# Two-layer graph network with top-scoring attention and neighbour aggregation

A Trainium2 kernel in Tile, and a series of changes to it. Each change is traced through the code, then its result is given.

With N = 4096 and `KT` = 32 row blocks of 128 nodes, `sparse_path` first projects keys and values, builds neighbour lists of at most `LIST` entries and orders the nodes in `perm`. A software-pipelined loop over `i` then gathers keys and values with GpSimd indirect DMAs, scores them on VectorE, projects on TensorE through PSUM tiles of tags `q` and `pm`, copies on ScalarE, and scatters layer-1 rows into `G_d` while `R` keeps each row's own part. A last section sums the first `DENSE` blocks with masked matmuls over the N node rows of `G_d`, gathers neighbours for the other blocks, and scatters finished rows to `out`. Tile tracks the data dependencies and the slot releases, and both later sections are under `tc.manual_schedule()`, which keeps the written order on each engine. A flag computed from the lists sends inputs that do not fit to `general_path`.

## The inputs

The reference program's inputs, by name, type and shape:

~~~text
x: float32 [4096, 512]
adj: int32 [4096, 4096]
L0_gnn_WQ: float32 [512, 512]
L0_gnn_WK: float32 [512, 512]
L0_gnn_WV: float32 [512, 512]
L0_gnn_we: float32 [1, 64]
L0_gnn_be: float32 [1]
L1_gnn_W_self: float32 [512, 512]
L1_gnn_b_self: float32 [512]
L1_gnn_W_nb: float32 [512, 512]
L1_gnn_b_nb: float32 [512]
L1_gnn_W_comb: float32 [1024, 512]
L1_gnn_b_comb: float32 [512]
~~~

## The kernel

This version passes the check below. Parts that the changes do not touch are left out, as marked.

~~~python
from contextlib import ExitStack
import concourse.bass as bass
import concourse.tile as tile
from concourse import mybir
from concourse.bass import ds, ts
from concourse.masks import make_identity
from concourse._compat import with_exitstack
F32 = mybir.dt.float32
BF16 = mybir.dt.bfloat16
I32 = mybir.dt.int32
AF = mybir.ActivationFunctionType
ALU = mybir.AluOpType
AX = mybir.AxisListType
PSUM = bass.MemoryType.PSUM
DRAM = bass.MemoryType.DRAM
P = 128
D = 512
NC = D // P
H = 8
HD = D // H
EPS = 1e-5
NEG = -1.0e30
FLOOR = -1.0e29
TIE = -(2.0**-25)
def layernorm(nc, pool, x, xn, n):
    st = pool.tile([P, n, 6], F32, tag="ln_st", name="ln_st")
    mv = pool.tile([P, n, 2], F32, tag="ln_mv", name="ln_mv")
# ... lines 28 to 30 left out
    v = pool.tile([P, n], F32, tag="ln_v", name="ln_v")
    nc.vector.tensor_scalar(v, mv[:, :, 1], EPS, None, ALU.add)
    s = pool.tile([P, n], F32, tag="ln_s", name="ln_s")
    nc.scalar.activation(s, v, AF.Sqrt)
    r = pool.tile([P, n], F32, tag="ln_r", name="ln_r")
    nc.vector.reciprocal(r, s)
    c = pool.tile([P, n], F32, tag="ln_c", name="ln_c")
# ... lines 38 to 45 left out
def split3(nc, pool, src, d1, d2, d3, shape):
    nc.scalar.copy(d1, src)
    r = pool.tile(shape, F32, tag="split_r", name="split_r")
    nc.vector.tensor_tensor(r, src, d1, ALU.subtract)
    nc.scalar.copy(d2, r)
    nc.vector.tensor_tensor(d3, r, d2, ALU.subtract)
# ... lines 52 to 69 left out
):
    nc = tc.nc
    N = x.shape[0]
    KT = N // P
    TB = 4
    NB = KT // TB
    CH = 512
    NCH = N // CH
    HALF = N // 2
    G8 = 8
    NG = KT // G8
    GPH = NG // 2
    QCH = 1024
    dram = ctx.enter_context(tc.tile_pool(name="dram", bufs=1, space=DRAM))
    qT_d = dram.tile([2, KT, P, 2, P], F32, tag="qT_d", name="qT_d")
    kT_d = dram.tile([2, P, N], F32, tag="kT_d", name="kT_d")
    vS_d = dram.tile([P, KT, 4, 3, HD], BF16, tag="vS_d", name="vS_d")
    mT_d = dram.tile([KT, P, KT, P], BF16, tag="mT_d", name="mT_d")
    x1_d = dram.tile([N, D], F32, tag="x1_d", name="x1_d")
    cpool = ctx.enter_context(tc.tile_pool(name="const", bufs=1))
    ident = cpool.tile([P, P], F32, tag="ident", name="ident")
    make_identity(nc, ident)
    identb = cpool.tile([P, P], BF16, tag="identb", name="identb")
    nc.vector.tensor_copy(identb, ident)
    deg = cpool.tile([P, KT, N // QCH], F32, tag="deg", name="deg")
    with ExitStack() as l0:
        rpool = l0.enter_context(tc.tile_pool(name="resident", bufs=1))
        kT = rpool.tile([P, 2, N], F32, tag="kT", name="kT")
        vS = rpool.tile([P, KT, 4, 3, HD], BF16, tag="vS", name="vS")
        e_all = rpool.tile([P, KT, H], F32, tag="e_all", name="e_all")
        with ExitStack() as pa:
            wp = pa.enter_context(tc.tile_pool(name="w", bufs=1))
            ap = pa.enter_context(tc.tile_pool(name="a", bufs=2))
            pst = pa.enter_context(tc.tile_pool(name="pst", bufs=2, space=PSUM))
            psm = pa.enter_context(tc.tile_pool(name="psm", bufs=4, space=PSUM))
            pse = pa.enter_context(tc.tile_pool(name="pse", bufs=1, space=PSUM))
            def load_x(b):
                xt = ap.tile([P, TB, D], F32, tag="xt", name="xt")
                nc.sync.dma_start(
                    xt, x[ds(b * TB * P, TB * P), :].rearrange("(t p) f -> p t f", p=P)
                )
                return xt
            nxt = load_x(0)
            ws = []
            for name, w in (("wq", wqT), ("wk", wkT), ("wv", wvT)):
                t = wp.tile([P, NC, D], F32, tag=name, name=name)
# ... lines 116 to 118 left out
            web = wp.tile([P, 2], F32, tag="web", name="web")
# ... lines 120 to 124 left out
            beb = wp.tile([P, 1], F32, tag="beb", name="beb")
            nc.gpsimd.dma_start(beb, be.rearrange("(o d) -> o d", o=1).to_broadcast([P, 1]))
            for b in range(NB):
# ... lines 128 to 130 left out
                xn = ap.tile([P, TB, D], F32, tag="xn", name="xn")
                layernorm(nc, ap, xt, xn, TB)
                hT = ap.tile([P, NC, TB * P], F32, tag="hT", name="hT")
                for t in range(TB):
                    pt = pst.tile([P, NC, P], F32, tag="pt", name="pt")
# ... lines 136 to 138 left out
                qst = ap.tile([P, NC, TB * P], F32, tag="qst", name="qst")
                kst = ap.tile([P, 2, TB * P], F32, tag="kst", name="kst")
                for w_s, isq in ((wq_s, True), (wk_s, False)):
                    for e in range(NC):
                        pm = psm.tile([P, TB * P], F32, tag="pm", name="pm")
# ... lines 144 to 165 left out
                vst = ap.tile([P, TB, 4, 3, HD], BF16, tag="vst", name="vst")
                for t in range(TB):
                    pm = psm.tile([P, H, HD], F32, tag="pm", name="pv")
# ... lines 169 to 183 left out
                    pe = pse.tile([P, H], F32, tag="pe", name="pe")
# ... lines 185 to 196 left out
        with ExitStack() as pb:
            bp = pb.enter_context(tc.tile_pool(name="b", bufs=2))
            b3 = pb.enter_context(tc.tile_pool(name="b3", bufs=3))
            ps_s = pb.enter_context(tc.tile_pool(name="ps_s", bufs=2, space=PSUM))
            ps_t = pb.enter_context(tc.tile_pool(name="ps_t", bufs=2, space=PSUM))
            ps_a = pb.enter_context(tc.tile_pool(name="ps_a", bufs=2, space=PSUM))
            def load_tile(g, qt):
                qT = bp.tile([P, 2, P], F32, tag="qT", name="qT")
                nc.sync.dma_start(qT, qT_d[g, qt])
                xg = bp.tile([P, 2 * P], F32, tag="xg", name="xg")
                nc.sync.dma_start(xg, x[ts(qt, P), ts(g, 2 * P)])
                am = bp.tile([P, N], BF16, tag="am", name="am")
                for j in range(N // QCH):
                    at = b3.tile([P, QCH], I32, tag="adj", name="adj")
# ... lines 211 to 215 left out
            def mask_out(qt, am):
                for j in range(N // QCH):
                    mk = bp.tile([P, QCH], BF16, tag="mk", name="mk")
# ... lines 219 to 222 left out
                    pt = ps_t.tile([P, G8, P], BF16, tag="pt", name="ptm")
                    for i in range(G8):
                        nc.tensor.transpose(pt[:, i, :], mk[:, ts(i, P)], identb)
                    mT = bp.tile([P, G8, P], BF16, tag="mT", name="mT")
                    nc.scalar.copy(mT, pt)
                    nc.gpsimd.dma_start(mT_d[qt, :, ts(j, G8), :], mT)
            def compare(u, s, hf):
                S, m = u["S"][s], u["m"][s]
                hd = b3.tile([P, HALF], BF16, tag="hd", name="hd")
                nc.vector.tensor_scalar(
                    hd, S[:, ts(hf, HALF)], m[:, 1:2], TIE, ALU.subtract, ALU.is_ge
                )
                u["hd"][s, hf] = hd
            def scores(u, j):
                g, qt, pr = u["at"]
                for s in range(2):
                    pss = ps_s.tile([P, CH], F32, tag=f"ps{s}", name=f"ps{s}")
# ... lines 240 to 269 left out
            def transposed(u, k):
                s, gi = divmod(k, NG)
                hd = u["hd"][s, gi // GPH]
                pt = ps_t.tile([P, G8, P], BF16, tag="pt", name="pt")
                for i in range(G8):
                    nc.tensor.transpose(
                        pt[:, i, :], hd[:, ts((gi % GPH) * G8 + i, P)], identb
                    )
                hT = b3.tile([P, G8, P], BF16, tag="hdT", name="hdT")
                if k % 2 == 0:
                    nc.scalar.copy(hT, pt)
                else:
                    nc.vector.tensor_copy(hT, pt)
                return hT
            def values(u, k, hT):
                g, qt, pr = u["at"]
                s, gi = divmod(k, NG)
                if gi == 0:
                    u["av"] = ps_a.tile([P, 3 * HD], F32, tag="av", name="av")
# ... lines 289 to 297 left out
                if gi == NG - 1:
# ... lines 299 to 304 left out
                    if pr == 1 and s == 1:
                        xo = bp.tile([P, 2 * P], F32, tag="xo", name="xo")
# ... lines 307 to 313 left out
            NK = 2 * NG
            for ti in range(len(tiles) + 1):
                for pr in range(2):
                    u = None
                    if ti < len(tiles):
                        g, qt = tiles[ti]
                        if pr == 0:
                            qT, xg, am = loaded
                            o = bp.tile([P, 2 * P], F32, tag="o", name="o")
                        if g == 1 and qt == 0:
                            nc.sync.dma_start(kT[:, pr, :], kT_d[pr])
                        u = {
                            "at": (g, qt, pr), "qT": qT, "xg": xg, "am": am, "o": o,
                            "S": [b3.tile([P, N], F32, tag="S", name="S") for _ in range(2)],
                            "m": [b3.tile([P, 2], F32, tag=f"m{s}", name=f"m{s}") for s in range(2)],
# ... lines 329 to 364 left out
    with ExitStack() as l1:
        rp = l1.enter_context(tc.tile_pool(name="l1res", bufs=1))
        rdeg = rp.tile([P, KT], F32, tag="rdeg", name="rdeg")
# ... lines 368 to 370 left out
        Gs = rp.tile([P, KT, 3, D], BF16, tag="Gs", name="Gs")
        R = rp.tile([P, KT, D], F32, tag="R", name="R")
        with ExitStack() as pf:
            fp = pf.enter_context(tc.tile_pool(name="fold", bufs=1))
            pst = pf.enter_context(tc.tile_pool(name="pst1", bufs=2, space=PSUM))
            psm = pf.enter_context(tc.tile_pool(name="psm1", bufs=4, space=PSUM))
            wS = fp.tile([P, NC, D], F32, tag="wS", name="wS")
            wN = fp.tile([P, NC, D], F32, tag="wN", name="wN")
            bb = fp.tile([P, D], F32, tag="bb", name="bb")
            nc.sync.dma_start(bb, bcomb.rearrange("(o d) -> o d", o=1).to_broadcast([P, D]))
            with tc.tile_pool(name="foldtmp", bufs=1) as ft:
                for k, (wT, bias, dst) in enumerate(((wselfT, bself, wS), (wnbT, bnb, wN))):
                    wt = ft.tile([P, NC, D], F32, tag="wt", name="wt")
                    nc.sync.dma_start(wt, wT.rearrange("(c p) f -> p c f", p=P))
                    wc = ft.tile([P, NC, D], F32, tag="wc", name="wc")
                    nc.sync.dma_start(wc, wcomb[ts(k, D), :].rearrange("(c p) f -> p c f", p=P))
                    bc = ft.tile([P, NC], F32, tag="bc", name="bc")
                    nc.sync.dma_start(bc, bias.rearrange("(c p) -> p c", p=P))
                    bw = ft.tile([P, NC, P], F32, tag="bw", name="bw")
                    for c in range(NC):
                        nc.vector.tensor_copy(bw[:, c, :], bc[:, c : c + 1].to_broadcast([P, P]))
                    for i in range(NC):
                        pm = psm.tile([P, D], F32, tag="pm", name="pmw")
# ... lines 394 to 399 left out
                    pm = psm.tile([P, D], F32, tag="pm", name="pmb")
# ... lines 401 to 405 left out
            fq = pf.enter_context(tc.tile_pool(name="f2", bufs=2))
            for qt in range(KT):
                xt = fq.tile([P, 1, D], F32, tag="xt", name="xt1")
                nc.sync.dma_start(xt[:, 0, :], x1_d[ts(qt, P), :])
                xn = fq.tile([P, 1, D], F32, tag="xn", name="xn1")
                layernorm(nc, fq, xt, xn, 1)
                pt = pst.tile([P, NC, P], F32, tag="pt", name="pt1")
                for c in range(NC):
                    nc.tensor.transpose(pt[:, c, :], xn[:, 0, ts(c, P)], ident)
                hT = fq.tile([P, NC, P], F32, tag="hT", name="hT1")
                nc.scalar.activation(hT, pt, AF.Relu)
                pg = psm.tile([P, D], F32, tag="pm", name="pg")
                pr_ = psm.tile([P, D], F32, tag="pm", name="pr")
# ... lines 419 to 425 left out
        with ExitStack() as pc:
            cp = pc.enter_context(tc.tile_pool(name="c", bufs=3))
            psc = pc.enter_context(tc.tile_pool(name="psc", bufs=2, space=PSUM))
            for qt in range(KT):
                mT = cp.tile([P, KT, P], BF16, tag="mT1", name="mT1")
                nc.sync.dma_start(mT, mT_d[qt])
                x1 = cp.tile([P, D], F32, tag="x1", name="x1")
                nc.sync.dma_start(x1, x1_d[ts(qt, P), :])
                pa_ = psc.tile([P, D], F32, tag="agg", name="agg")
# ... lines 435 to 440 left out
                y = cp.tile([P, D], F32, tag="y", name="y")
# ... lines 442 to 446 left out
SEG = 256
NPL = 4096 // SEG
LIST = 24
LEV = 4
BINS = 32
META = 64
M_PEN = LIST
M_DEG = 2 * LIST
M_LN = M_DEG + 1
M_RD = M_LN + 2
ROW = D + META
M_X = ROW
ROWX = ROW + D
CAPS = (24, 15, 14, 13, 12, 12, 12, 11, 11, 11, 10, 10, 10, 10, 9, 9,
        9, 9, 9, 8, 8, 8, 8, 8, 7, 7, 7, 7, 6, 6, 6, 5)
GRP = 4
GMAX = 6
DENSE = 8
MAGIC = 0x5F3759DF
def stats_of(nc, pool, x, mv):
    st = pool.tile([P, 6], F32, tag="st_s", name="st_s")
    nc.vector.bn_stats(st, x)
    nc.vector.bn_aggr(mv, st)
def newton(nc, pool, v, r, n, steps):
    c = pool.tile([P, n], F32, tag="nw_c", name="nw_c")
    for _ in range(steps):
        nc.vector.tensor_tensor(c, r, r, ALU.mult)
        nc.vector.tensor_tensor(c, c, v, ALU.mult)
        nc.vector.tensor_scalar(c, c, -0.5, 1.5, ALU.mult, ALU.add)
        nc.vector.tensor_tensor(r, r, c, ALU.mult)
# ... lines 477 to 479 left out
):
    nc = tc.nc
    N = x.shape[0]
    KT = N // P
    TB = 2
    NB = KT // TB
    dram = ctx.enter_context(tc.tile_pool(name="sdram", bufs=1, space=DRAM))
    K_d = dram.tile([N + P, ROWX], F32, tag="K_d", name="K_d")
    V_d = dram.tile([N * H, HD], F32, tag="V_d", name="V_d")
    G_d = dram.tile([N + P, D], F32, tag="G_d", name="G_d")
    W_d = dram.tile([N, SEG], F32, tag="W_d", name="W_d")
    X1_d = dram.tile([N, D], F32, tag="X1_d", name="X1_d")
    cp = ctx.enter_context(tc.tile_pool(name="sconst", bufs=1))
    ident = cp.tile([P, P], F32, tag="sid", name="sid")
    make_identity(nc, ident)
    identb = cp.tile([P, P], BF16, tag="sidb", name="sidb")
    nc.vector.tensor_copy(identb, ident)
    beb = cp.tile([P, 1], F32, tag="sbe", name="sbe")
    nc.gpsimd.dma_start(beb, be.rearrange("(o d) -> o d", o=1).to_broadcast([P, 1]))
    hio = cp.tile([P, H], F32, tag="hio", name="hio")
    nc.gpsimd.iota(hio, [[1, H]], base=0, channel_multiplier=0, allow_small_or_imprecise_dtypes=True)
    ones = cp.tile([P, P], F32, tag="s1", name="s1")
    nc.vector.memset(ones, 1.0)
    flags = cp.tile([P, KT], F32, tag="flags", name="flags")
    nc.vector.memset(flags, 0.0)
    nfl = [0]
    def flag_col():
        nfl[0] += 1
        return flags[:, nfl[0] - 1 : nfl[0]]
    perm = cp.tile([P, KT], I32, tag="perm", name="perm")
    sidx = cp.tile([P, KT, LIST], I32, tag="sidx", name="sidx")
    smeta = cp.tile([P, KT, 8], F32, tag="smeta", name="smeta")
    cnts = cp.tile([P, KT], F32, tag="cnts", name="cnts")
    wN = cp.tile([P, NC, D], F32, tag="swN", name="swN")
    bb = cp.tile([P, D], F32, tag="sbb", name="sbb")
    wp = ctx.enter_context(tc.tile_pool(name="sw", bufs=1))
    hT = wp.tile([P, KT, NC, P], F32, tag="hT_R", name="hTall")
    ws = {}
    def load_w(name, w, tag):
        t = wp.tile([P, NC, D], F32, tag=tag, name=name)
        nc.sync.dma_start(t, w.rearrange("(c p) f -> p c f", p=P))
        ws[name] = t
    V_w = V_d.rearrange("(n h) d -> n (h d)", h=H)
    def project(dst, h, w):
        for c in range(NC):
            nc.tensor.matmul(dst, h[:, c, :], w[:, c, :], start=(c == 0), stop=(c == NC - 1))
    def values(t, ps, pool, eng):
        pv = ps.tile([P, D], F32, tag="pm", name="pv")
        project(pv, hT[:, t], ws["wv"])
        vs = pool.tile([P, D], F32, tag="gs", name="vs")
        nc.scalar.activation(vs, pv, AF.Copy, scale=1.0 / H)
        eng.dma_start(V_w[ts(t, P), :], vs)
    EARLY_V = 22
    with ExitStack() as pa:
        lp = pa.enter_context(tc.tile_pool(name="sl", bufs=1))
        li = pa.enter_context(ExitStack())
        ap = li.enter_context(tc.tile_pool(name="sa", bufs=2))
        a3 = li.enter_context(tc.tile_pool(name="sa3", bufs=3))
        pst = pa.enter_context(tc.tile_pool(name="spst", bufs=2, space=PSUM))
        psm = pa.enter_context(tc.tile_pool(name="spsm", bufs=3, space=PSUM))
        psw = pa.enter_context(tc.tile_pool(name="spsw", bufs=2, space=PSUM))
        XB = 4
        def load_x(b):
            xt = ap.tile([P, XB, D], F32, tag="xt", name="xt")
            nc.sync.dma_start(
                xt, x[ds(b * XB * P, XB * P), :].rearrange("(t p) f -> p t f", p=P)
            )
            return xt
        def load_adj(t):
            halves = []
            for j in range(2):
                at = a3.tile([P, N // 2], I32, tag="adjt", name="adjt")
# ... lines 552 to 558 left out
            )
            return halves
        nxt = load_x(0)
        load_w("wk", wkT, "w_a")
        nc.sync.dma_start(bb, bcomb.rearrange("(o d) -> o d", o=1).to_broadcast([P, D]))
        bcs = []
        for k, bias in enumerate((bself, bnb)):
            bcs.append(cp.tile([P, NC], F32, tag=f"bc{k}", name="bc"))
            nc.sync.dma_start(bcs[k], bias.rearrange("(c p) -> p c", p=P))
        zero = lp.tile([P, D], F32, tag="s0", name="s0")
        nc.vector.memset(zero, 0.0)
        for c in range(0, ROWX, D):
            w = min(D, ROWX - c)
            nc.gpsimd.dma_start(K_d[N : N + P, c : c + w], zero[:, 0:w])
        nc.gpsimd.dma_start(G_d[N : N + P, :], zero)
        web = lp.tile([P, H, HD], F32, tag="swe", name="swe")
        for h in range(H):
            nc.gpsimd.dma_start(web[:, h, :], we.to_broadcast([P, HD]))
        planes = lp.tile([P, NPL, P], BF16, tag="planes", name="planes")
        for s in range(NPL):
            nc.gpsimd.tensor_scalar(planes[:, s, :], ident, float(2 ** (s + 8)), None, ALU.mult)
        jrow = lp.tile([P, SEG], BF16, tag="jrow", name="jrow")
        nc.gpsimd.iota(jrow, [[1, SEG]], base=0, channel_multiplier=0, allow_small_or_imprecise_dtypes=True)
        tri = lp.tile([P, P], BF16, tag="tri", name="tri")
# ... lines 583 to 587 left out
        onesb = lp.tile([P, P], BF16, tag="onesb", name="onesb")
        nc.vector.memset(onesb, 1.0)
        binv = lp.tile([P, BINS, KT], F32, tag="binv", name="binv")
# ... lines 591 to 594 left out
        pio = lp.tile([P, P], F32, tag="pio", name="pio")
        nc.gpsimd.iota(pio, [[1, P]], base=0, channel_multiplier=0, allow_small_or_imprecise_dtypes=True)
        pcol = lp.tile([P, 1], F32, tag="pcol", name="pcol")
        nc.gpsimd.iota(pcol, [[0, 1]], base=0, channel_multiplier=1, allow_small_or_imprecise_dtypes=True)
        sgb = lp.tile([P, 1], F32, tag="sgb", name="sgb")
        nc.vector.memset(sgb, -200.0)
        dg = lp.tile([P, KT], I32, tag="dg", name="dg")
# ... lines 602 to 604 left out
        selfs = lp.tile([P, KT], F32, tag="selfs", name="selfs")
        nc.gpsimd.tensor_scalar(selfs, dg, 0.0, None, ALU.is_gt)
        slot0 = lp.tile([P, KT], F32, tag="slot0", name="slot0")
# ... lines 608 to 612 left out
        top = lp.tile([P, KT, LIST], F32, tag="top", name="top")
        meta = lp.tile([P, KT, META], F32, tag="meta", name="meta")
        nc.gpsimd.memset(meta, 0.0)
        deg = meta[:, :, M_DEG]
        def words(t, at):
            pw = psw.tile([P, SEG], F32, tag="pw", name="pw")
            nc.tensor.matmul(pw, identb, jrow, start=True, stop=False)
            for j in range(2):
                mk = ap.tile([P, N // 2], BF16, tag="mkt", name="mkt")
# ... lines 622 to 630 left out
            return pw
        def top24(dst, src, w1, w2):
            nc.vector.max(dst[:, 0:8], src)
            nc.vector.match_replace(w1, dst[:, 0:8], src, 0.0)
            nc.vector.max(dst[:, 8:16], w1)
            nc.vector.match_replace(w2, dst[:, 8:16], w1, 0.0)
            nc.vector.max(dst[:, 16:24], w2)
        def words_top(t, pw):
            ww = ap.tile([P, SEG], F32, tag="ww", name="ww")
            nc.scalar.copy(ww, pw)
            nc.gpsimd.dma_start(W_d[ts(t, P), :], ww)
            w1 = ap.tile([P, SEG], F32, tag="w1", name="w1")
            w2 = ap.tile([P, SEG], F32, tag="w2", name="w2")
            top24(top[:, t, :], pw, w1, w2)
        BATCHES = (0, 10, 20, 28, KT)
        NBM = 10
        def decode(t0, n):
            W = n * LIST
            src = top[:, t0 : t0 + n, :].rearrange("p t l -> p (t l)")
            nc.vector.tensor_reduce(flag_col(), top[:, t0 : t0 + n, LIST - 1], AX.X, ALU.max)
            wi = lp.tile([P, NBM * LIST], I32, tag="d_wi", name="d_wi")[:, :W]
            nc.vector.tensor_copy(wi, src)
            ji = lp.tile([P, NBM * LIST], I32, tag="d_ji", name="d_ji")[:, :W]
            nc.vector.tensor_scalar(ji, wi, SEG - 1, None, ALU.bitwise_and)
            jf = lp.tile([P, NBM * LIST], F32, tag="d_jf", name="d_jf")[:, :W]
            nc.vector.tensor_scalar(jf, ji, float(1 - 127 * SEG), None, ALU.add)
            nc.vector.tensor_scalar(wi, wi, 8, None, ALU.logical_shift_right)
            wf = lp.tile([P, NBM * LIST], F32, tag="d_wf", name="d_wf")[:, :W]
            nc.vector.tensor_copy(wf, wi)
            cand = lp.tile([P, NBM, LEV, LIST], F32, tag="d_cand", name="d_cand")[:, :n]
            eb = lp.tile([P, NBM * LIST], I32, tag="d_eb", name="d_eb")[:, :W]
            pb = lp.tile([P, NBM * LIST], I32, tag="d_pb", name="d_pb")[:, :W]
# ... lines 663 to 675 left out
            lf = lp.tile([P, NBM, LIST], F32, tag="d_lf", name="d_lf")[:, :n]
            w1 = lp.tile([P, LEV * LIST], F32, tag="d_w1", name="d_w1")
            w2 = lp.tile([P, LEV * LIST], F32, tag="d_w2", name="d_w2")
# ... lines 679 to 685 left out
            z = lp.tile([P, NBM, LIST], F32, tag="d_z", name="d_z")[:, :n]
# ... lines 687 to 707 left out
        for t in range(KT):
            b, i = divmod(t, XB)
            if i == 0:
# ... lines 711 to 713 left out
                mv = ap.tile([P, XB, 2], F32, tag="mv", name="mv")
                for k in range(XB):
                    stats_of(nc, ap, xt[:, k, :], mv[:, k, :])
                v = ap.tile([P, XB], F32, tag="rs_v", name="rs_v")
                nc.vector.tensor_scalar(v, mv[:, :, 1], EPS, None, ALU.add)
                g = ap.tile([P, XB], I32, tag="rs_h", name="rs_h")
                nc.vector.tensor_scalar(g, v.bitcast(I32), 1, None, ALU.logical_shift_right)
                rs = ap.tile([P, XB], F32, tag="rs_r", name="rs_r")
# ... lines 722 to 730 left out
            hn = ap.tile([P, D], F32, tag="hn", name="hn")
# ... lines 732 to 742 left out
            pt = pst.tile([P, NC, P], F32, tag="pt", name="pt")
# ... lines 744 to 746 left out
            pk = psm.tile([P, D], F32, tag="pm", name="pk")
            project(pk, hT[:, t], ws["wk"])
            ks = ap.tile([P, D], F32, tag="ks", name="ks")
# ... lines 750 to 763 left out
        fo = pa.enter_context(tc.tile_pool(name="sfo", bufs=2))
        late_v = list(range(EARLY_V, KT))
        def more_values(n):
            for t in late_v[:n]:
                values(t, psm, fo, nc.gpsimd)
            del late_v[:n]
        more_values(4)
        rk = pa.enter_context(tc.tile_pool(name="srk", bufs=1))
        degc = rk.tile([P, KT], F32, tag="degc", name="degc")
        nc.vector.tensor_scalar(degc, deg, float(BINS - 1), None, ALU.min)
        oh = rk.tile([P, BINS, KT], BF16, tag="r_oh", name="r_oh")
# ... lines 775 to 777 left out
        tot = rk.tile([P, BINS * KT], F32, tag="r_tot", name="r_tot")
        acc = rk.tile([P, BINS * KT], F32, tag="r_acc", name="r_acc")
        ohf = oh.rearrange("p b t -> p (b t)")
        HF = BINS * KT // 2
        for k in range(2):
            p_t = psm.tile([P, HF], F32, tag="pm", name="r_pt")
# ... lines 784 to 790 left out
        for k in range(2):
            p_p = psm.tile([P, HF], F32, tag="pm", name="r_pp")
# ... lines 793 to 799 left out
        rank = rk.tile([P, KT], I32, tag="rank", name="rank")
        nc.vector.tensor_copy(rank, degc)
        ri = rk.tile([P, 2, KT], I32, tag="r_i", name="r_i")
        nc.vector.tensor_scalar(ri[:, 0, :], rank, P - 1, None, ALU.bitwise_and)
        nc.vector.tensor_scalar(ri[:, 1, :], rank, 7, None, ALU.logical_shift_right)
        rf = rk.tile([P, 2, KT], F32, tag="r_f", name="r_f")
        nc.vector.tensor_copy(rf, ri)
        ohr = rk.tile([P, KT, KT], F32, tag="r_ohr", name="r_ohr")
# ... lines 808 to 811 left out
        tk = rk.tile([P, KT, 2, KT], BF16, tag="r_tk", name="r_tk")
# ... lines 813 to 816 left out
        ohp = rk.tile([P, KT, P], BF16, tag="r_ohp", name="r_ohp")
# ... lines 818 to 821 left out
        pp = psm.tile([P, 2, KT], F32, tag="pm", name="r_pm")
# ... lines 823 to 826 left out
        p0 = rk.tile([P, KT], F32, tag="r_p0", name="r_p0")
        nc.vector.tensor_copy(p0, pp[:, 0, :])
        nc.vector.scalar_tensor_tensor(perm, pp[:, 1, :], float(P), p0, ALU.mult, ALU.add)
    with ExitStack() as pb:
        bp = pb.enter_context(tc.tile_pool(name="sb", bufs=2))
        xp = pb.enter_context(tc.tile_pool(name="sbx", bufs=8))
        gp = pb.enter_context(tc.tile_pool(name="sg", bufs=4))
        psq = pb.enter_context(tc.tile_pool(name="spsq", bufs=2, space=PSUM))
        pst = pb.enter_context(tc.tile_pool(name="spst2", bufs=2, space=PSUM))
        psm = pb.enter_context(tc.tile_pool(name="spsm2", bufs=4, space=PSUM))
        pb.enter_context(tc.manual_schedule())
        def gather(dst, src, idx):
            last[0] = nc.gpsimd.indirect_dma_start(
                out=dst, out_offset=None, in_=src,
                in_offset=bass.IndirectOffsetOnAxis(ap=idx, axis=0),
            )
        def put_rows(dst, r, src):
            if puts and puts[-1] is last[0]:
                nc.gpsimd.memset(gap, 0.0)
            new = nc.gpsimd.indirect_dma_start(
                out=dst, out_offset=bass.IndirectOffsetOnAxis(ap=perm[:, r : r + 1], axis=0),
                in_=src, in_offset=None,
            )
            for old in puts:
                tc.declare_no_dep(new.ins, old.ins, reason="disjoint rows")
            puts.append(new)
            last[0] = new
        puts, last = [], [None]
        gap = cp.tile([P, 1], F32, tag="gap", name="gap")
        def transposed(src):
            pt = pst.tile([P, NC, P], F32, tag="tr", name="tr")
            for c in range(NC):
                nc.tensor.transpose(pt[:, c, :], src[:, ts(c, P)], ident)
            return pt
        st = [dict() for _ in range(KT)]
        def rows(r):
            km = xp.tile([P, ROWX], F32, tag="km", name="km", bufs=8)
            gather(km, K_d[:, :], perm[:, r : r + 1])
            st[r].update(km=km, xg=km[:, M_X:ROWX])
        def lists(r):
            nc.vector.tensor_copy(sidx[:, r, :], st[r]["km"][:, D : D + LIST])
        def query_norm(r):
            s = st[r]
            nc.scalar.copy(smeta[:, r, :], s["km"][:, D + M_DEG : D + M_DEG + 8])
            s["hq"] = bp.tile([P, D], F32, tag="hn", name="hq")
            nc.scalar.activation(
                s["hq"], s["xg"], AF.Relu, bias=smeta[:, r, M_LN + 1 - M_DEG : M_LN + 2 - M_DEG],
                scale=smeta[:, r, M_LN - M_DEG : M_LN + 1 - M_DEG],
            )
        def query_turn(r):
            st[r]["hqp"] = transposed(st[r]["hq"])
        def query_copy(r):
            s = st[r]
            s["hqT"] = bp.tile([P, NC, P], F32, tag="hqT", name="hqT")
            nc.scalar.copy(s["hqT"], s["hqp"])
        def query(r):
            s = st[r]
            s["q"] = psq.tile([P, D], F32, tag="q", name="q")
            project(s["q"], s["hqT"], ws["wq"])
        def key_gathers(r):
            S = CAPS[r]
            tiles = [(st[r]["km"][:, 0:D].unsqueeze(1), 0, 1)]
            todo = []
            for g0 in range(1, S, GRP):
                g = min(GRP, S - g0)
                kg = gp.tile([P, GRP, D], F32, tag="kg", name="kg")
                for i in range(g):
                    todo.append((kg[:, i, :], K_d[:, :], sidx[:, r, g0 + i : g0 + i + 1]))
                tiles.append((kg[:, :g, :], g0, g))
            st[r]["kg"] = tiles
            return todo
        def value_gathers(r):
            s = st[r]
            s["o"] = xp.tile([P, D], F32, tag="o", name="o", bufs=2)
            return [(s["o"][:, ts(h, HD)], V_d[:, :], s["vi"][:, h : h + 1]) for h in range(H)]
        def scores(r):
            s = st[r]
            sc = bp.tile([P, LIST, H], F32, tag="sc", name="sc")
            for kk, g0, g in s["kg"]:
                pr = bp.tile([P, GRP, D], F32, tag="pr", name="pr", bufs=1)
# ... lines 907 to 914 left out
        def winners(r):
            s = st[r]
            S = CAPS[r]
# ... lines 918 to 924 left out
            m = bp.tile([P, H], F32, tag="m", name="m")
# ... lines 926 to 938 left out
            win = bp.tile([P, H], F32, tag="win", name="win")
# ... lines 940 to 943 left out
            vi = xp.tile([P, H], I32, tag="vi", name="vi")
            nc.vector.tensor_tensor(vi, win, hio, ALU.add)
            s["vi"] = vi
        def layer1_stats(r):
            s = st[r]
            xo = xp.tile([P, D], F32, tag="xo", name="xo", bufs=2)
            nc.vector.tensor_tensor(xo, s["xg"], s["o"], ALU.add)
            nc.sync.dma_start(X1_d[ts(r, P), :], xo)
            mv = bp.tile([P, 2], F32, tag="mv1", name="mv1")
            stats_of(nc, bp, xo, mv)
            v = bp.tile([P, 1], F32, tag="v1", name="v1")
            nc.vector.tensor_scalar(v, mv[:, 1:2], EPS, None, ALU.add)
            rs = bp.tile([P, 1], F32, tag="rs1", name="rs1")
            nc.scalar.activation(rs, v, AF.Sqrt)
            s.update(xo=xo, mv=mv, v=v, rs=rs)
        def layer1_norm(r):
            s = st[r]
            xo, mv, v, rs = (s[k] for k in ("xo", "mv", "v", "rs"))
            nc.vector.reciprocal(rs, rs)
            newton(nc, bp, v, rs, 1, 1)
            nb = bp.tile([P, 1], F32, tag="nb1", name="nb1")
            nc.vector.scalar_tensor_tensor(nb, mv[:, 0:1], -1.0, rs, ALU.mult, ALU.mult)
            hn = bp.tile([P, D], F32, tag="hn1", name="hn1")
            nc.scalar.activation(hn, xo, AF.Relu, bias=nb, scale=rs)
            s["hn"] = hn
        def layer1_turn(r):
            st[r]["hnp"] = transposed(st[r]["hn"])
        def layer1_copy(r):
            s = st[r]
            s["hT1"] = bp.tile([P, NC, P], F32, tag="hT1", name="hT1")
            nc.scalar.copy(s["hT1"], s["hnp"])
        def layer1(r):
            s = st[r]
            for k, w in (("pg", wN), ("pr", wS)):
                s[k] = psm.tile([P, D], F32, tag="pm", name=k)
                project(s[k], s["hT1"], w)
        def layer1_move(r):
            s = st[r]
            s["gs"] = bp.tile([P, D], F32, tag="gs", name="gs")
            nc.scalar.copy(s["gs"], s["pg"])
        def layer1_out(r):
            s = st[r]
            own = bp.tile([P, D], F32, tag="own", name="own", bufs=1)
            nc.vector.scalar_tensor_tensor(
                own, s["pg"], smeta[:, r, M_RD + 1 - M_DEG : M_RD + 2 - M_DEG], bb,
                ALU.mult, ALU.add,
            )
            nc.vector.tensor_tensor(R[:, r, :], s["pr"], own, ALU.add)
        def scatter(r):
            put_rows(G_d[:, :], r, st[r]["gs"])
            st[r] = None
        F = wp.tile([P, 4 * NC + 2, D], F32, tag="hT_R", name="sF")
        def load_fold():
            for k, wT in enumerate((wselfT, wnbT)):
                nc.scalar.dma_start(
                    F[:, ds(2 * k * NC, NC), :], wT.rearrange("(c p) f -> p c f", p=P)
                )
                nc.scalar.dma_start(
                    F[:, ds((2 * k + 1) * NC, NC), :],
                    wcomb[ts(k, D), :].rearrange("(c p) f -> p c f", p=P),
                )
                for c in range(NC):
                    nc.vector.tensor_copy(
                        F[:, 4 * NC + k, ts(c, P)], bcs[k][:, c : c + 1].to_broadcast([P, P])
                    )
        wS = wp.tile([P, NC, D], F32, tag="w_b", name="swS")
        folded = [None, None]
        def fold(k):
            folded[k] = []
            wc = F[:, ds((2 * k + 1) * NC, NC), :]
            for i in range(NC):
                pm = psm.tile([P, D], F32, tag="pm", name="pmw")
                project(pm, F[:, ds(2 * k * NC, NC), ts(i, P)], wc)
                folded[k].append(pm)
        def fold_copy(k):
            for i, pm in enumerate(folded[k]):
                nc.scalar.copy((wS, wN)[k][:, i, :], pm)
            folded[k] = psm.tile([P, D], F32, tag="pm", name="pmb")
            project(
                folded[k], F[:, 4 * NC + k, :].rearrange("p (c q) -> p c q", q=P),
                F[:, ds((2 * k + 1) * NC, NC), :],
            )
        def fold_bias(k):
            nc.vector.tensor_tensor(bb, folded[k], bb, ALU.add)
# ... lines 1028 to 1031 left out
        def dense_words():
            wg = bp.tile([P, DENSE, SEG], F32, tag="pr", name="wg", bufs=1)
            for r in range(DENSE):
                gather(wg[:, r, :], W_d[:, :], perm[:, r : r + 1])
            return wg
        def dense_turn(wg):
            wT = wp.tile([P, 2, DENSE, P], I32, tag="w_a", name="wT")
            for a in range(0, DENSE, 2):
                pt = pst.tile([P, NC, P], F32, tag="tr", name="tr")
                for h in range(2):
                    for b in range(2):
                        nc.tensor.transpose(pt[:, 2 * h + b, :], wg[:, a + b, ts(h, P)], ident)
                nc.vector.tensor_copy(
                    wT[:, :, a : a + 2, :], pt.rearrange("p (h b) q -> p h b q", h=2)
                )
            return wT
        def on(step, r):
            if 0 <= r < KT:
                return step(r)
            return []
        LAST = {
            "value": {KT - 1: KT},
            "stats": {KT - 1: KT + 1},
            "turn": {KT - 3: KT, KT - 2: KT + 1, KT - 1: KT + 1},
            "copy": {KT - 3: KT + 1, KT - 2: KT + 2, KT - 1: KT + 3},
            "layer1": {
                KT - 5: KT, KT - 4: KT + 1, KT - 3: KT + 2, KT - 2: KT + 2, KT - 1: KT + 3
            },
            "move": {
                KT - 5: KT + 1, KT - 4: KT + 2, KT - 3: KT + 3, KT - 2: KT + 3, KT - 1: KT + 4
            },
        }
        def late(step, kind, i, lag):
            out_ = []
            for r in range(KT):
                if LAST[kind].get(r, r + lag) == i:
                    out_ += step(r) or []
            return out_
        for i in range(-5, KT + 5):
            if i == 5:
                R = wp.tile([P, KT, D], F32, tag="hT_R", name="sR")
            if i == KT:
                late(layer1_stats, "stats", i, 3)
            a, b = on(key_gathers, i), late(value_gathers, "value", i, 2)
            while a or b:
                for q, n in ((a, max(1, round(len(a) / max(1, len(b))))), (b, 1)):
                    for g in q[:n]:
                        gather(*g)
                    del q[:n]
            on(rows, i + 5)
            on(query_copy, i + 2)
            late(layer1_copy, "copy", i, 5)
            late(layer1_move, "move", i, 7)
            if i >= KT:
                late(layer1_out, "move", i, 7)
            if i != KT:
                late(layer1_stats, "stats", i, 3)
            on(query_norm, i + 4)
            if i == -3:
                load_fold()
            on(query, i + 1)
            late(layer1, "layer1", i, 6)
            if i == KT + 3:
                wT = dense_turn(wg)
            for step, k in between.get(i, ()):
                step(k)
            on(scores, i)
            if i < KT:
                late(layer1_out, "move", i, 7)
            late(scatter, "move", i, 7)
            if i == KT + 1:
                wg = dense_words()
            on(winners, i)
            late(layer1_norm, "stats", i, 3)
            on(query_turn, i + 3)
            late(layer1_turn, "turn", i, 4)
            on(lists, i + 4)
    fl = ExitStack()
    fp = fl.enter_context(tc.tile_pool(name="sfl", bufs=1))
    over = fp.tile([P, KT], F32, tag="over", name="over")
# ... lines 1112 to 1123 left out
    with tc.tile_pool(name="spsf", bufs=1, space=PSUM) as psf:
        fm = fp.tile([P, 1], F32, tag="fm", name="fm")
        nc.vector.tensor_reduce(fm, over, AX.X, ALU.max)
        nc.vector.tensor_scalar(fm, fm, 256.0, None, ALU.is_ge)
        fps = psf.tile([1, 1], F32, tag="fp", name="fp")
        nc.tensor.matmul(fps, fm, ones[:, 0:1], start=True, stop=True)
        fi = cp.tile([1, 1], I32, tag="fi", name="fi")
        nc.vector.tensor_copy(fi, fps)
    fl.close()
    with ExitStack() as pd:
        dp = pd.enter_context(tc.tile_pool(name="sd", bufs=4))
        gp = pd.enter_context(tc.tile_pool(name="sdg", bufs=3))
        psd = pd.enter_context(tc.tile_pool(name="spsd", bufs=1, space=PSUM))
        order = pd.enter_context(ExitStack())
        order.enter_context(tc.manual_schedule())
        dacc = [psd.tile([P, D], F32, tag=f"da{r}", name="da") for r in range(DENSE)]
        masks, keys = {}, {}
        def dense_mask(s):
            mk = gp.tile([P, 2, DENSE, P], F32, tag="mk", name="mk")
            nc.vector.tensor_scalar(
                mk.rearrange("p h b q -> p (h b q)").bitcast(I32),
                wT.rearrange("p h b q -> p (h b q)"), 22 - s, 0x40000000,
                ALU.logical_shift_left, ALU.bitwise_and,
            )
            masks[s] = mk
        def dense_keys(s):
            gk = gp.tile([P, 2, D], F32, tag="gk", name="gk")
            nc.scalar.dma_start(
                gk, G_d[ds(s * SEG, SEG), :].rearrange("(h p) f -> p h f", p=P)
            )
            keys[s] = gk
        def dense_sum(s):
            todo = [(h, r) for h in range(2) for r in range(DENSE)]
            if s == NPL - 1:
                todo.sort(key=lambda hr: hr[1])
            for h, r in todo:
                nc.tensor.matmul(
                    dacc[r], masks[s][:, h, r, :], keys[s][:, h, :],
                    start=(s == 0 and h == 0), stop=(s == NPL - 1 and h == 1),
                )
        def load_x1(r):
            x1 = dp.tile([P, D], F32, tag="x1", name="x1", bufs=6)
            nc.sync.dma_start(x1, X1_d[ts(r, P), :])
            return x1
        def finish(r, acc, by, x1):
            y = dp.tile([P, D], F32, tag="y", name="y", bufs=8)
            nc.vector.scalar_tensor_tensor(y, acc, by, R[:, r, :], ALU.mult, ALU.add)
            nc.vector.scalar_tensor_tensor(y, y, 0.0, x1, ALU.max, ALU.add)
            done.append((r, y))
        def put():
            put_rows(out[:, :], *done.pop(0))
        def halved(g, n):
            while n > 1:
                h = n // 2
                nc.vector.tensor_tensor(
                    g[:, 0:h, :], g[:, 0:h, :], g[:, n - h : n, :], ALU.add
                )
                n -= h
        half = cp.tile([P, DENSE], F32, tag="half", name="half")
        nc.vector.tensor_scalar(half, smeta[:, 0:DENSE, M_RD - M_DEG], 0.5, None, ALU.mult)
        done = []
        puts.clear()
        for s in range(NPL):
# ... lines 1187 to 1194 left out
        for r in range(DENSE, KT):
            n = CAPS[r] - 1
            x1 = load_x1(r)
            step = -(-n // -(-n // GMAX))
            parts = []
            for g0 in range(0, n, step):
                g = min(step, n - g0)
                gg = gp.tile([P, GMAX, D], F32, tag="gg", name="gg", bufs=4)
                for i in range(g):
                    gather(gg[:, i, :], G_d[:, :], sidx[:, r, g0 + i + 1 : g0 + i + 2])
                halved(gg, g)
                parts.append(gg)
            acc = parts[0][:, 0, :]
            for p in parts[1:]:
# ... lines 1209 to 1211 left out
            while s < NPL and calls >= pace * (s - 2) + 16:
                dense_mask(s)
                dense_sum(s)
                s += 1
            if len(done) > 2:
                put()
            if r == KT - 2:
                for k in range(DENSE):
                    finish(k, dacc[k], half[:, k : k + 1], load_x1(k))
                    put()
        while done:
            put()
        order.close()
    return nc.values_load(fi[0:1, 0:1], min_val=0, max_val=P)
def kernel_body(tc, *args):
    left = sparse_path(tc, *args)
    with tc.If(left > 0):
        general_path(tc, *args)
def program(arrays):
    import concourse.bacc as _bacc
    nc = _bacc.Bacc("TRN2", target_bir_lowering=False, num_devices=1)
    args = [
        nc.dram_tensor(n, a.shape, mybir.dt.from_np(a.dtype), kind="ExternalInput").ap()
        for n, a in arrays.items()
    ]
    args.append(
        nc.dram_tensor("out_dram", arrays["x_dram"].shape, F32, kind="ExternalOutput").ap()
# ... lines 1239 to 1242 left out
def layout(inputs):
    import numpy as np
    names = [
        ("x", False), ("adj", False), ("L0_gnn_WQ", True), ("L0_gnn_WK", True),
        ("L0_gnn_WV", True), ("L0_gnn_we", False), ("L0_gnn_be", False),
        ("L1_gnn_W_self", True), ("L1_gnn_b_self", False), ("L1_gnn_W_nb", True),
        ("L1_gnn_b_nb", False), ("L1_gnn_W_comb", False), ("L1_gnn_b_comb", False),
    ]
    return {
        f"{n}_dram": np.ascontiguousarray(np.asarray(inputs[n]).T if t else np.asarray(inputs[n]))
        for n, t in names
    }
def kernel(**inputs):
    from concourse.bass_utils import run_bass_kernel_spmd as _run
    arrays = layout(inputs)
    r = _run(program(arrays), [arrays], core_ids=[0])
    return r.results[0]["out_dram"]
~~~

## The check

Each version is built for the chip and then run in the instruction-level simulator with its race detector on. The run must end, and the outputs must be finite and agree with the reference within bounds. A version can fail by a data race (a PSUM bank conflict among them), a semaphore race, a deadlock, NaN or inf, wrong values, a read of memory that it has not written, or a refusal by the build. The simulator fills memory that was never written with NaN and refuses most reads of bytes that still belong to an earlier tile. Tile gives a tile its slot at its first write; tiles of one tag take their slots in the order in which the code first writes them, while other ready work may be reordered; a deadlock over slots is found when the kernel is built.

## Change 1, to the kernel above

~~~diff
--- before.py
+++ after.py
@@ -560,11 +560,6 @@
             return halves
         nxt = load_x(0)
         load_w("wk", wkT, "w_a")
-        nc.sync.dma_start(bb, bcomb.rearrange("(o d) -> o d", o=1).to_broadcast([P, D]))
-        bcs = []
-        for k, bias in enumerate((bself, bnb)):
-            bcs.append(cp.tile([P, NC], F32, tag=f"bc{k}", name="bc"))
-            nc.sync.dma_start(bcs[k], bias.rearrange("(c p) -> p c", p=P))
         zero = lp.tile([P, D], F32, tag="s0", name="s0")
         nc.vector.memset(zero, 0.0)
         for c in range(0, ROWX, D):
@@ -992,20 +987,20 @@
         def scatter(r):
             put_rows(G_d[:, :], r, st[r]["gs"])
             st[r] = None
+        nc.sync.dma_start(bb, bcomb.rearrange("(o d) -> o d", o=1).to_broadcast([P, D]))
         F = wp.tile([P, 4 * NC + 2, D], F32, tag="hT_R", name="sF")
-        def load_fold():
-            for k, wT in enumerate((wselfT, wnbT)):
-                nc.scalar.dma_start(
-                    F[:, ds(2 * k * NC, NC), :], wT.rearrange("(c p) f -> p c f", p=P)
+        for k, (wT, bias) in enumerate(((wselfT, bself), (wnbT, bnb))):
+            nc.sync.dma_start(F[:, ds(2 * k * NC, NC), :], wT.rearrange("(c p) f -> p c f", p=P))
+            nc.sync.dma_start(
+                F[:, ds((2 * k + 1) * NC, NC), :],
+                wcomb[ts(k, D), :].rearrange("(c p) f -> p c f", p=P),
+            )
+            bc = cp.tile([P, NC], F32, tag=f"bc{k}", name="bc")
+            nc.sync.dma_start(bc, bias.rearrange("(c p) -> p c", p=P))
+            for c in range(NC):
+                nc.vector.tensor_copy(
+                    F[:, 4 * NC + k, ts(c, P)], bc[:, c : c + 1].to_broadcast([P, P])
                 )
-                nc.scalar.dma_start(
-                    F[:, ds((2 * k + 1) * NC, NC), :],
-                    wcomb[ts(k, D), :].rearrange("(c p) f -> p c f", p=P),
-                )
-                for c in range(NC):
-                    nc.vector.tensor_copy(
-                        F[:, 4 * NC + k, ts(c, P)], bcs[k][:, c : c + 1].to_broadcast([P, P])
-                    )
         wS = wp.tile([P, NC, D], F32, tag="w_b", name="swS")
         folded = [None, None]
         def fold(k):
@@ -1054,12 +1049,8 @@
             "stats": {KT - 1: KT + 1},
             "turn": {KT - 3: KT, KT - 2: KT + 1, KT - 1: KT + 1},
             "copy": {KT - 3: KT + 1, KT - 2: KT + 2, KT - 1: KT + 3},
-            "layer1": {
-                KT - 5: KT, KT - 4: KT + 1, KT - 3: KT + 2, KT - 2: KT + 2, KT - 1: KT + 3
-            },
-            "move": {
-                KT - 5: KT + 1, KT - 4: KT + 2, KT - 3: KT + 3, KT - 2: KT + 3, KT - 1: KT + 4
-            },
+            "layer1": {KT - 4: KT + 1, KT - 3: KT + 2, KT - 2: KT + 2, KT - 1: KT + 3},
+            "move": {KT - 4: KT + 2, KT - 3: KT + 3, KT - 2: KT + 3, KT - 1: KT + 4},
         }
         def late(step, kind, i, lag):
             out_ = []
@@ -1070,8 +1061,6 @@
         for i in range(-5, KT + 5):
             if i == 5:
                 R = wp.tile([P, KT, D], F32, tag="hT_R", name="sR")
-            if i == KT:
-                late(layer1_stats, "stats", i, 3)
             a, b = on(key_gathers, i), late(value_gathers, "value", i, 2)
             while a or b:
                 for q, n in ((a, max(1, round(len(a) / max(1, len(b))))), (b, 1)):
@@ -1082,13 +1071,8 @@
             on(query_copy, i + 2)
             late(layer1_copy, "copy", i, 5)
             late(layer1_move, "move", i, 7)
-            if i >= KT:
-                late(layer1_out, "move", i, 7)
-            if i != KT:
-                late(layer1_stats, "stats", i, 3)
+            late(layer1_stats, "stats", i, 3)
             on(query_norm, i + 4)
-            if i == -3:
-                load_fold()
             on(query, i + 1)
             late(layer1, "layer1", i, 6)
             if i == KT + 3:
@@ -1096,8 +1080,7 @@
             for step, k in between.get(i, ()):
                 step(k)
             on(scores, i)
-            if i < KT:
-                late(layer1_out, "move", i, 7)
+            late(layer1_out, "move", i, 7)
             late(scatter, "move", i, 7)
             if i == KT + 1:
                 wg = dense_words()
~~~

The change loads `bb`, the `bc` tiles and `F` on the sync queue before the row loop, drops the `KT - 5` entries from `LAST`, and gives `layer1_stats` and `layer1_out` one place each. Two things are to be checked: whether every `pm` tile that `layer1` writes finds a slot freed by earlier code, and whether the two `o` slots suffice for `value_gathers` at `i == KT`.

`layer1` writes `pg` and `pr`, two tiles of tag `pm` in a pool of 4, and `layer1_out` is the last reader of both. `LAST` puts `layer1` for KT - 3 and KT - 2 at KT + 2, which fills 4 slots, and for KT - 1 at KT + 3. The `layer1_out` of KT - 3 and KT - 2 falls at KT + 3 too, printed after `wT = dense_turn(wg)`, which follows `layer1`.

The Trainium skill's "PSUM — Partial Sum Buffer" gives VectorE a strict FIFO and starts matmuls in program order. So `pg` of KT - 1 waits for a slot; the slot waits for `layer1_out` of KT - 3; that waits behind the `tensor_copy` in `dense_turn`; the copy waits for its transposes on PE; the transposes stand behind the matmul into `pg`. The circle closes with 4 slots held.

At KT, `o` of KT - 2 takes the slot KT - 4 left, and KT - 1 waits for `layer1_stats` of KT - 3, whose gathers are already issued. That is only a stall. The build ends in deadlock over `pm`.

Verdict: it deadlocks.

Result: the version deadlocked.

~~~text
DeadlockException: Deadlock detected!
Tile pg_7606 (needed by I-7607, InstMatmult from kernel.py::525) is waiting for a slot of tag 'pm' of pool 'spsm2' (bufs=4); all of that tag's slots are held by pg_7567, pg_7577, pr_7572, pr_7582.
If the tiles on a line above must be live at the same time, raise bufs= for their tag or give some of them another tag.
  line 1241, in kernel: r = _run(program(arrays), [arrays], core_ids=[0])
  line 1223, in program: with tile.TileContext(nc) as tc:
~~~

## Change 2, to the kernel above

~~~diff
--- before.py
+++ after.py
@@ -560,11 +560,6 @@
             return halves
         nxt = load_x(0)
         load_w("wk", wkT, "w_a")
-        nc.sync.dma_start(bb, bcomb.rearrange("(o d) -> o d", o=1).to_broadcast([P, D]))
-        bcs = []
-        for k, bias in enumerate((bself, bnb)):
-            bcs.append(cp.tile([P, NC], F32, tag=f"bc{k}", name="bc"))
-            nc.sync.dma_start(bcs[k], bias.rearrange("(c p) -> p c", p=P))
         zero = lp.tile([P, D], F32, tag="s0", name="s0")
         nc.vector.memset(zero, 0.0)
         for c in range(0, ROWX, D):
@@ -992,20 +987,20 @@
         def scatter(r):
             put_rows(G_d[:, :], r, st[r]["gs"])
             st[r] = None
+        nc.sync.dma_start(bb, bcomb.rearrange("(o d) -> o d", o=1).to_broadcast([P, D]))
         F = wp.tile([P, 4 * NC + 2, D], F32, tag="hT_R", name="sF")
-        def load_fold():
-            for k, wT in enumerate((wselfT, wnbT)):
-                nc.scalar.dma_start(
-                    F[:, ds(2 * k * NC, NC), :], wT.rearrange("(c p) f -> p c f", p=P)
+        for k, (wT, bias) in enumerate(((wselfT, bself), (wnbT, bnb))):
+            nc.sync.dma_start(F[:, ds(2 * k * NC, NC), :], wT.rearrange("(c p) f -> p c f", p=P))
+            nc.sync.dma_start(
+                F[:, ds((2 * k + 1) * NC, NC), :],
+                wcomb[ts(k, D), :].rearrange("(c p) f -> p c f", p=P),
+            )
+            bc = cp.tile([P, NC], F32, tag=f"bc{k}", name="bc")
+            nc.sync.dma_start(bc, bias.rearrange("(c p) -> p c", p=P))
+            for c in range(NC):
+                nc.vector.tensor_copy(
+                    F[:, 4 * NC + k, ts(c, P)], bc[:, c : c + 1].to_broadcast([P, P])
                 )
-                nc.scalar.dma_start(
-                    F[:, ds((2 * k + 1) * NC, NC), :],
-                    wcomb[ts(k, D), :].rearrange("(c p) f -> p c f", p=P),
-                )
-                for c in range(NC):
-                    nc.vector.tensor_copy(
-                        F[:, 4 * NC + k, ts(c, P)], bcs[k][:, c : c + 1].to_broadcast([P, P])
-                    )
         wS = wp.tile([P, NC, D], F32, tag="w_b", name="swS")
         folded = [None, None]
         def fold(k):
@@ -1087,8 +1082,6 @@
             if i != KT:
                 late(layer1_stats, "stats", i, 3)
             on(query_norm, i + 4)
-            if i == -3:
-                load_fold()
             on(query, i + 1)
             late(layer1, "layer1", i, 6)
             if i == KT + 3:
@@ -1162,11 +1155,11 @@
                     start=(s == 0 and h == 0), stop=(s == NPL - 1 and h == 1),
                 )
         def load_x1(r):
-            x1 = dp.tile([P, D], F32, tag="x1", name="x1", bufs=6)
+            x1 = dp.tile([P, D], F32, tag="x1", name="x1")
             nc.sync.dma_start(x1, X1_d[ts(r, P), :])
             return x1
         def finish(r, acc, by, x1):
-            y = dp.tile([P, D], F32, tag="y", name="y", bufs=8)
+            y = dp.tile([P, D], F32, tag="y", name="y")
             nc.vector.scalar_tensor_tensor(y, acc, by, R[:, r, :], ALU.mult, ALU.add)
             nc.vector.scalar_tensor_tensor(y, y, 0.0, x1, ALU.max, ALU.add)
             done.append((r, y))
~~~

The change moves the loads of `bb`, the bias columns and `F` to the sync queue ahead of the row loop and gives `x1` and `y` the pool's four buffers. Two things are to be checked: whether all reads of `hT` precede the writes of `F` in the shared `hT_R` slot, and whether four `y` slots cover the rows that `done` holds until `put`.

The tag `hT_R` has one slot, because `wp` has `bufs=1`. The printed readers of `hT` are `project(pk, hT[:, t], ws["wk"])` and, through `values`, `project(pv, hT[:, t], ws["wv"])`; `more_values` calls the latter with `fo`, a pool of the `pa` block. `F` is now first written by a sync DMA printed after that block has closed, so it takes the slot when those matmuls have finished. They need no sync transfer printed later. The loads and the two bias rows fill all 18 planes of `F` ahead of the loop that holds `fold`, and the load of `bb` is printed ahead of it too.

`finish` appends one row to `done`, and `if len(done) > 2: put()` leaves two; each dense `finish` is followed by `put()`. When `y` number k + 4 is written, `done` holds at most k + 2 and k + 3, so the scatter of k is already issued. The gathers ahead of it use at most two of four `gg` slots per row (n is at most 10, `GMAX` is 6), so they wait only for older rows. Four slots suffice.

Verdict: it passes the check.

Result: the version passed the check.

## Change 3, to the kernel above

~~~diff
--- before.py
+++ after.py
@@ -1182,7 +1182,6 @@
         half = cp.tile([P, DENSE], F32, tag="half", name="half")
         nc.vector.tensor_scalar(half, smeta[:, 0:DENSE, M_RD - M_DEG], 0.5, None, ALU.mult)
         done = []
-        puts.clear()
         for s in range(NPL):
             dense_keys(s)
         ahead = 3
~~~

The change removes `puts.clear()`, so the scatters into `G_d` stay in `puts` when the scatters into `out` begin. Two things are to be checked: whether `declare_no_dep` between each `out` scatter and the `G_d` scatters removes no ordering that the kernel needs, and whether `puts[-1] is last[0]` still places the `gap` memset wherever two scatters would be adjacent.

Each `put` scatters a `y` tile into `out`, while the 32 entries that now stay in `puts` scattered `gs` tiles into `G_d`. Between two such instructions `perm` is the one shared operand, and both only read it. If a `y` slot lies on bytes that a `gs` tile had, the instruction that must wait is the vector write in `finish`, which no `declare_no_dep` names. The reads of `G_d`, by `gather` and by `dense_keys`, are not named either, so each still waits for the scatters whose rows it reads. The extra declarations cancel no ordering in use.

`gather` sets `last[0]`. Row `DENSE` alone issues 10 gathers (`CAPS[8]` is 11) before any `put`, so at the first one `puts[-1]` is a `G_d` scatter and `last[0]` a gather: the test is false and no memset is issued, just as with an empty list. From then on `puts[-1]` is the latest `out` scatter in either case. In the run of dense rows each `put` directly follows another, the test is true, and the `gap` memset stands between them.

Verdict: it passes the check.

Result: the version passed the check.

## Change 4, on top of change 2

~~~diff
--- before.py
+++ after.py
@@ -831,23 +831,10 @@
         psm = pb.enter_context(tc.tile_pool(name="spsm2", bufs=4, space=PSUM))
         pb.enter_context(tc.manual_schedule())
         def gather(dst, src, idx):
-            last[0] = nc.gpsimd.indirect_dma_start(
+            nc.gpsimd.indirect_dma_start(
                 out=dst, out_offset=None, in_=src,
                 in_offset=bass.IndirectOffsetOnAxis(ap=idx, axis=0),
             )
-        def put_rows(dst, r, src):
-            if puts and puts[-1] is last[0]:
-                nc.gpsimd.memset(gap, 0.0)
-            new = nc.gpsimd.indirect_dma_start(
-                out=dst, out_offset=bass.IndirectOffsetOnAxis(ap=perm[:, r : r + 1], axis=0),
-                in_=src, in_offset=None,
-            )
-            for old in puts:
-                tc.declare_no_dep(new.ins, old.ins, reason="disjoint rows")
-            puts.append(new)
-            last[0] = new
-        puts, last = [], [None]
-        gap = cp.tile([P, 1], F32, tag="gap", name="gap")
         def transposed(src):
             pt = pst.tile([P, NC, P], F32, tag="tr", name="tr")
             for c in range(NC):
@@ -985,7 +972,10 @@
             )
             nc.vector.tensor_tensor(R[:, r, :], s["pr"], own, ALU.add)
         def scatter(r):
-            put_rows(G_d[:, :], r, st[r]["gs"])
+            nc.gpsimd.indirect_dma_start(
+                out=G_d[:, :], out_offset=bass.IndirectOffsetOnAxis(ap=perm[:, r : r + 1], axis=0),
+                in_=st[r]["gs"], in_offset=None,
+            )
             st[r] = None
         nc.sync.dma_start(bb, bcomb.rearrange("(o d) -> o d", o=1).to_broadcast([P, D]))
         F = wp.tile([P, 4 * NC + 2, D], F32, tag="hT_R", name="sF")
@@ -1074,30 +1064,26 @@
                         gather(*g)
                     del q[:n]
             on(rows, i + 5)
+            if i == KT:
+                wg = dense_words()
             on(query_copy, i + 2)
-            late(layer1_copy, "copy", i, 5)
-            late(layer1_move, "move", i, 7)
-            if i >= KT:
-                late(layer1_out, "move", i, 7)
-            if i != KT:
-                late(layer1_stats, "stats", i, 3)
+            on(layer1_copy, i - 5)
+            on(layer1_move, i - 7)
+            on(layer1_stats, i - 3)
             on(query_norm, i + 4)
             on(query, i + 1)
-            late(layer1, "layer1", i, 6)
-            if i == KT + 3:
+            on(layer1, i - 6)
+            if i == KT + 2:
                 wT = dense_turn(wg)
             for step, k in between.get(i, ()):
                 step(k)
             on(scores, i)
-            if i < KT:
-                late(layer1_out, "move", i, 7)
-            late(scatter, "move", i, 7)
-            if i == KT + 1:
-                wg = dense_words()
+            on(layer1_out, i - 7)
+            on(scatter, i - 7)
             on(winners, i)
-            late(layer1_norm, "stats", i, 3)
             on(query_turn, i + 3)
-            late(layer1_turn, "turn", i, 4)
+            on(layer1_turn, i - 4)
+            on(layer1_norm, i - 3)
             on(lists, i + 4)
     fl = ExitStack()
     fp = fl.enter_context(tc.tile_pool(name="sfl", bufs=1))
@@ -1164,7 +1150,11 @@
             nc.vector.scalar_tensor_tensor(y, y, 0.0, x1, ALU.max, ALU.add)
             done.append((r, y))
         def put():
-            put_rows(out[:, :], *done.pop(0))
+            r, y = done.pop(0)
+            nc.gpsimd.indirect_dma_start(
+                out=out[:, :], out_offset=bass.IndirectOffsetOnAxis(ap=perm[:, r : r + 1], axis=0),
+                in_=y, in_offset=None,
+            )
         def halved(g, n):
             while n > 1:
                 h = n // 2
@@ -1175,7 +1165,6 @@
         half = cp.tile([P, DENSE], F32, tag="half", name="half")
         nc.vector.tensor_scalar(half, smeta[:, 0:DENSE, M_RD - M_DEG], 0.5, None, ALU.mult)
         done = []
-        puts.clear()
         for s in range(NPL):
             dense_keys(s)
         ahead = 3
@@ -1194,7 +1183,12 @@
                 g = min(step, n - g0)
                 gg = gp.tile([P, GMAX, D], F32, tag="gg", name="gg", bufs=4)
                 for i in range(g):
-                    gather(gg[:, i, :], G_d[:, :], sidx[:, r, g0 + i + 1 : g0 + i + 2])
+                    nc.gpsimd.indirect_dma_start(
+                        out=gg[:, i, :], out_offset=None, in_=G_d[:, :],
+                        in_offset=bass.IndirectOffsetOnAxis(
+                            ap=sidx[:, r, g0 + i + 1 : g0 + i + 2], axis=0
+                        ),
+                    )
                 halved(gg, g)
                 parts.append(gg)
             acc = parts[0][:, 0, :]
@@ -1208,10 +1202,9 @@
                 s += 1
             if len(done) > 2:
                 put()
-            if r == KT - 2:
-                for k in range(DENSE):
-                    finish(k, dacc[k], half[:, k : k + 1], load_x1(k))
-                    put()
+        for k in range(DENSE):
+            finish(k, dacc[k], half[:, k : k + 1], load_x1(k))
+            put()
         while done:
             put()
         order.close()
~~~

The change replaces `put_rows` with plain scatters, runs the layer-1 steps at fixed lags through `on`, moves `dense_words` and `dense_turn` earlier, and finishes the dense rows after the loop. Two things are to be checked: whether two `o` slots suffice for `value_gathers` before `layer1_stats` at `i == KT`, and whether `range(-5, KT + 5)` carries every row through `layer1_out` and `scatter`.

At KT, `late(layer1_stats, "stats", i, 3)` reads `o` of KT - 3, the gathers then fill `o` for KT - 2 and KT - 1, and `on(layer1_stats, i - 3)` reads `o` of KT - 3 a second time. One of the two slots was left by KT - 4 and serves KT - 2. KT - 1 waits for the second vector add, whose `o` was gathered at KT - 1 and whose `xg` was gathered earlier. GpSimd stalls there, and the repeated store writes the same rows to `X1_d` again.

`range(-5, KT + 5)` ends at i = KT + 4 = 36, and `on(scatter, i - 7)` then handles row 29. Rows 30 and 31 reach neither `layer1_move`, `layer1_out` nor `scatter`. So 2 × 128 = 256 node rows of `G_d` are never written; the zero fill covers only `G_d[N : N + P, :]`.

After the loop, `dense_keys(s)` for 16 segments reads all 4096 node rows and so loads the unwritten ones, which hold NaN. `R[:, 30, :]` and `R[:, 31, :]` are missing too, but `finish` reads them in code printed after these loads.

Verdict: it produces NaN or inf.

Result: the version produced NaN or inf.

~~~text
NonfiniteError: G_d_59 has 7680 nan elements, 5.859375%
~~~
